# Perceiver cross-attention block with 4-bit dequantised LoRA layers and Fourier experts

A Trainium2 kernel in raw Bass, and a series of changes to it. Each change is traced through the code, then its result is given.

The kernel has three stages: `prologue` normalises `x` and makes the queries, `attention` walks 7 chunks of 896 keys over 8 key/value heads with a running maximum, and `tail` runs the output projection, the LoRA layers, the gated feed-forward part and the Fourier term. During attention the sync engine also streams quantised codes and scales, gpsimd and vector turn them into weight tiles, and 56 of the 58 tiles go to DRAM through `weights`. Context pieces pass through one staging buffer `ctx_st`: gpsimd rounds each into `ctx_hi`, subtracts to get `ctx_lo`, and its `ctx_split` increments let sync load the next piece. In `tail`, sync loads 44 pairs of weight tiles into the 13 slots of `wring`; the tensor engine streams 38 of them, and vector adds the six pairs 16 to 21 into `qkv_sum`. Every engine runs its own program, and explicit semaphores such as `w_in`, `w_used` and `qkv_summed` order the rest.

## The inputs

The reference program's inputs, by name, type and shape:

~~~text
x: float32 [1, 64, 512]
ctx_4096: float32 [1, 6272, 512]
L0_xattn_Wq: float32 [512, 4096]
L0_xattn_bq: float32 [4096]
L0_xattn_Wkv: float32 [512, 2048]
L0_xattn_bkv: float32 [2048]
L0_xattn_Wo: float32 [4096, 512]
L0_xattn_bo: float32 [512]
L0_attn_codes_attn: int32 [4, 512, 512]
L0_attn_scales_attn: float32 [4, 512, 8]
L0_attn_codes_gu: int32 [2, 1792, 512]
L0_attn_scales_gu: float32 [2, 1792, 8]
L0_attn_codes_down: int32 [512, 1792]
L0_attn_scales_down: float32 [512, 28]
L0_attn_lora_A_h: float32 [6, 16, 512]
L0_attn_lora_A_down: float32 [16, 1792]
L0_attn_lora_B_attn: float32 [4, 512, 16]
L0_attn_lora_B_gu: float32 [2, 1792, 16]
L0_attn_lora_B_down: float32 [512, 16]
L0_ffn_W_base: float32 [512, 512]
L0_ffn_b_base: float32 [512]
L0_ffn_enc0: float32 [32, 512]
L0_ffn_enc1: float32 [8, 512]
L0_ffn_coefs0: float32 [3, 512, 32]
L0_ffn_coefs1: float32 [3, 512, 8]
L0_ffn_mask0: bool [3, 512, 32]
L0_ffn_mask1: bool [3, 512, 8]
~~~

## The kernel

This version passes the check below. Parts that the changes do not touch are left out, as marked.

~~~python
from contextlib import ExitStack
import numpy as np
import concourse.bass as bass
from concourse import mybir
ALU = mybir.AluOpType
ACT = mybir.ActivationFunctionType
AX_X = mybir.AxisListType.X
F32 = mybir.dt.float32
F32R = mybir.dt.float32r
I32 = mybir.dt.int32
U16 = mybir.dt.uint16
U8 = mybir.dt.uint8
P = 128
HID = 512
KT = HID // P
TOK = 64
KEYS = 6272
D = 128
NKV = 8
G = 4
NH = NKV * G
ROWS = G * TOK
RT = ROWS // P
CT = 7
CHUNK = CT * P
NCH = KEYS // CHUNK
HALF = CHUNK // 2
SCALE = float(1.0 / np.sqrt(D))
FFN = 1792
FT = FFN // P
RANK = 16
R0, R1, NEXP = 32, 8, 3
RR = R0 + R1
QBLK = 64
# ... lines 35 to 38 left out
TW = 512
ATT_TILES = 4 * KT
GU_COLS = 2 * FFN // TW
GU_TILES = KT * GU_COLS
NT = ATT_TILES + GU_TILES + FT
EXTRA = NT - NCH * NKV
HW = TW // 2
PIECE = CHUNK // 4
PIECES = KT * (CHUNK // PIECE)
PAIR_PIECES = (5, 5, 5, 1)
EPS = 1e-5
LOWEST = -3.0e38
def split_matmuls(nc, out, hi, lo, rhi, rlo, start=True, stop=True):
    nc.tensor.matmul(out, hi, rhi, start=start, stop=False)
    nc.tensor.matmul(out, hi, rlo, start=False, stop=False)
    return nc.tensor.matmul(out, lo, rhi, start=False, stop=stop)
def wait_apart(eng, sem, value, passed):
    eng.wait_ge(sem, value)
    eng.sem_inc(passed, 1)
def perceiver_block(nc, x, ctx_t, wq, bq, wkv, bk, bv, wo, bo, codes, scales, lora_a, lora_a_down, lora_b,
                    lora_b_down, w_base, b_base, enc, coefs, mask, fourier, ident_in, out):
    with ExitStack() as top:
        def sem(name):
            return top.enter_context(nc.semaphore(name))
        def sb(stack, name, shape, dt):
            return stack.enter_context(nc.sbuf_tensor(name, shape, dt))
        def psum(stack, name, shape):
            return stack.enter_context(nc.psum_tensor(name, shape, F32))
        weights = nc.dram_tensor("expanded_weights", [NT - EXTRA, P, TW], F32).ap()
        four_dram = nc.dram_tensor("folded_fourier", [RR, HID], F32).ap()
# ... lines 69 to 88 left out
def prologue(nc, ctx_t, x, wq, bq, wkv, bk, bv, coefs, mask, fourier, ident_in, ident, acc, denom, maxes, bv_sb,
             bk_sb, four_dram, wkv_hi, wkv_lo, q_hi, q_lo, ctx_hi, ctx_lo, sem, sb, psum):
    STAGES = 3
    WQ_SLOTS = 3
    NG = NH // 8
    CTX_LOADS = KT // 2
    with ExitStack() as st:
# ... lines 96 to 129 left out
        LOADS = KT + CTX_LOADS
        block = st.enter_context(nc.Block())
        @block.sync
        def _(sp):
            sp.dma_start(x_sb[:], x).then_inc(x_in, 16)
            sp.dma_start(ident[:], ident_in).then_inc(x_in, 16)
            for dst, src in ((bq_sb, bq), (bk_sb, bk), (bv_sb, bv)):
                sp.dma_start(dst[:], src).then_inc(vecs_in, 16)
            for g in range(NG * 2):
                if g >= WQ_SLOTS:
                    sp.wait_ge(q_psum, g - WQ_SLOTS + 1)
                sp.dma_start(wq_sb[:, g % WQ_SLOTS], wq[:, :, g * TW:(g + 1) * TW]).then_inc(
                    wq_in[g % WQ_SLOTS], 16)
            sp.wait_ge(folded_out, 1)
            sp.dma_start(four_dram, w_four[:]).then_inc(four_stored, 16)
            sp.wait_ge(four_stored, 16)
        @block.scalar
        def _(act):
            def load(n):
                src, place, _, _ = staged(n)
                act.dma_start(place, src).then_inc(stage_in[n % STAGES], 16)
            for n in range(STAGES):
                load(n)
            act.wait_ge(var_ready, 1)
            nc.scalar.activation(mv[:, 3:4], mv[:, 2:3], ACT.Sqrt).then_inc(std_ready, 1)
            for n in range(LOADS):
                _, place, hi, _ = staged(n)
                act.wait_ge(stage_in[n % STAGES], 16 * (n // STAGES + 1))
                nc.scalar.activation(hi, place, ACT.Copy).then_inc(stage_rounded, 1)
                if n >= 1 and n - 1 + STAGES < LOADS:
                    act.wait_ge(stage_split, n)
                    load(n - 1 + STAGES)
        @block.gpsimd
        def _(pool):
            pool.dma_start(co[:], coefs).then_inc(coef_in, 16)
            pool.dma_start(mk[:], mask).then_inc(coef_in, 16)
            pool.dma_start(four[:], fourier).then_inc(coef_in, 16)
            nc.gpsimd.memset(acc[:], 0.0)
            nc.gpsimd.memset(denom[:], 0.0)
            nc.gpsimd.memset(maxes[:], LOWEST)
            pool.wait_ge(coef_in, 48)
            nc.gpsimd.tensor_copy(cm[:], mk[:]).then_inc(masked, 1)
            pool.wait_ge(masked, 1)
            nc.gpsimd.tensor_tensor(cm[:], cm[:], co[:], ALU.mult).then_inc(masked, 1)
            pool.wait_ge(masked, 2)
            nc.gpsimd.tensor_tensor(ws[:], cm[:, :, 0, :], cm[:, :, 1, :], ALU.add).then_inc(masked, 1)
            pool.wait_ge(masked, 3)
            nc.gpsimd.tensor_tensor(ws[:], ws[:], cm[:, :, 2, :], ALU.add).then_inc(summed, 1)
        @block.vector
        def _(dve):
            dve.wait_ge(x_in, 32)
            nc.vector.bn_stats(stats[:], x_sb[:]).then_inc(ln_step, 1)
            dve.wait_ge(ln_step, 1)
            nc.vector.bn_aggr(mv[:, 0:2], stats[:]).then_inc(ln_step, 1)
            dve.wait_ge(ln_step, 2)
            nc.vector.tensor_scalar(mv[:, 2:3], mv[:, 1:2], EPS, None, ALU.add).then_inc(var_ready, 1)
            dve.wait_ge(std_ready, 1)
            nc.vector.reciprocal(mv[:, 2:3], mv[:, 3:4]).then_inc(ln_step, 1)
            dve.wait_ge(ln_step, 3)
            nc.vector.tensor_scalar(xhat[:], x_sb[:], mv[:, 0:1], mv[:, 2:3], ALU.subtract,
                                    ALU.mult).then_inc(xhat_ready, 1)
            dve.wait_ge(xt_psum, 1)
            nc.vector.tensor_copy(xt[:], p_x[:]).then_inc(xt_ready, 1)
            dve.wait_ge(vecs_in, 48)
            def split_stage(n):
                _, place, hi, lo = staged(n)
                dve.wait_ge(stage_rounded, n + 1)
                nc.vector.tensor_tensor(lo, place, hi.bitcast(F32), ALU.subtract).then_inc(stage_split, 1)
            def finish_queries(g):
                dve.wait_ge(q_psum, 2 * g + 2)
                heads = q_f[:, g % 2].rearrange("p (h t) -> p h t", h=8)
                nc.vector.tensor_tensor(heads, p_q[:, g % 2].rearrange("p (h t) -> p h t", h=8),
                                        bq_sb[:, 8 * g:8 * g + 8].unsqueeze(2).broadcast_to([P, 8, TOK]),
                                        ALU.add).then_inc(q_biased, 1)
                dve.wait_ge(q_biased, g + 1)
                two = slice(2 * g, 2 * g + 2)
                q3 = q_f[:, g % 2].rearrange("p (h r) -> p h r", h=2)
                nc.vector.tensor_copy(q_hi[:, two], q3).then_inc(q_rounded, 1)
                dve.wait_ge(q_rounded, g + 1)
                nc.vector.tensor_tensor(q_lo[:, two], q3, q_hi[:, two].bitcast(F32), ALU.subtract)
            for n in range(LOADS):
                split_stage(n)
                if n == 2:
                    finish_queries(0)
                    dve.wait_ge(folded, 1)
                    nc.vector.tensor_scalar(w_four[:], p_w[:], 0.5, None, ALU.mult).then_inc(folded_out, 1)
                elif n > 2:
                    finish_queries(n - 2)
        @block.tensor
        def _(pe):
            pe.wait_ge(xhat_ready, 1)
            for k in range(KT):
                t = nc.tensor.transpose(p_x[:, k, :], xhat[:, k * P:(k + 1) * P], ident[0:TOK, 0:TOK])
            t.then_inc(xt_psum, 1)
            pe.wait_ge(xt_ready, 1)
            for g in range(2 * NG):
                pe.wait_ge(wq_in[g % WQ_SLOTS], 16 * (g // WQ_SLOTS + 1))
                if g >= 4 and g % 2 == 0:
                    pe.wait_ge(q_biased, g // 2 - 1)
                for h in range(4):
                    col = (g % 2) * 4 * TOK + h * TOK
                    for k in range(KT):
                        m = nc.tensor.matmul(p_q[:, (g // 2) % 2, col:col + TOK],
                                             wq_sb[:, g % WQ_SLOTS, k, h * D:(h + 1) * D], xt[:, k, :],
                                             start=(k == 0), stop=(k == KT - 1))
                m.then_inc(q_psum, 1)
                if g == 1:
                    pe.wait_ge(summed, 1)
                    for k in range(KT):
                        m = nc.tensor.matmul(p_w[:], ws[:, k, :], four[:, k, :], start=(k == 0), stop=(k == KT - 1))
                    m.then_inc(folded, 1)
def attention(nc, ctx_t, codes, scales, weights, ident, acc, denom, maxes, bk_sb,
              wkv_hi, wkv_lo, q_hi, q_lo, even_hi, even_lo, sem, sb, psum):
    with ExitStack() as st:
# ... lines 244 to 285 left out
        NB = NCH * NKV
        KV_USES = CT + 4
        def v_use(s, h, t):
            return 2 + KV_USES * (4 * s + h // 2) + t
        def k_use(s, h, c):
            return 2 + KV_USES * (4 * s + h // 2) + CT + 2 * (h % 2) + c
        def v_bank(h, t):
            return (h // 2 + t) % 2
        def k_bank(h, c):
            return (h // 2 + 1 + c) % 2
        block = st.enter_context(nc.Block())
        @block.sync
        def _(sp):
            def load_ctx(s, piece, first=False):
                if not first:
                    sp.wait_ge(ctx_split, PIECES * (s - 1) + piece)
                k, q = piece // 4, piece % 4
                sp.dma_start(ctx_st[:], ctx_t[s, k, :, q * PIECE:(q + 1) * PIECE]).then_inc(ctx_in, 16)
            def codes_of(n, first=False):
                if not first:
                    sp.wait_ge(code_narrow, n)
                sp.dma_start(code[:], codes[n]).then_inc(code_in, 16)
            def scales_of(n, first=False):
                if not first:
                    sp.wait_ge(scaled, 2 * n)
                for b in range(2):
                    sp.dma_start(scale[b * QBLK:(b + 1) * QBLK, :],
                                 scales[n, b].partition_broadcast(QBLK)).then_inc(scale_in, 16)
            def tile_out(n):
                for b in range(2):
                    sp.wait_ge(scaled, 2 * n + b + 1)
                    sp.dma_start(weights[n, :, b * HW:(b + 1) * HW], leaf[:, b, 4, :]).then_inc(weight_out[b], 16)
            codes_of(0, True)
            scales_of(0, True)
            def chunk(s, last):
                piece = 0
                for pair in range(NKV // 2):
                    n = NKV * s + 2 * pair
                    start = isinstance(n, int) and n == 0
                    if not last:
                        load_ctx(s + 1, piece, start)
                    codes_of(n + 1)
                    if not start:
                        tile_out(n - 1)
                        scales_of(n)
                    if not (last and pair == NKV // 2 - 1):
                        codes_of(n + 2)
                    tile_out(n)
                    scales_of(n + 1)
                    for q in range(1, PAIR_PIECES[pair]):
                        if not last:
                            load_ctx(s + 1, piece + q)
                    piece += PAIR_PIECES[pair]
            chunk(0, False)
            with sp.Fori(1, NCH - 1) as s:
                chunk(s, False)
            chunk(NCH - 1, True)
            tile_out(NB - 1)
            for b in range(2):
                sp.wait_ge(weight_out[b], 16 * NB)
        @block.gpsimd
        def _(pool):
            def split_ctx(s, piece, half):
                n, k = PIECES * (s - 1) + piece, piece // 4
                keys = slice(piece % 4 * PIECE, (piece % 4 + 1) * PIECE)
                wait_apart(pool, ctx_in, 16 * (n + 1), pool_passed)
                nc.gpsimd.tensor_copy(ctx_hi[half][:, k, keys], ctx_st[:]).then_inc(ctx_rounded, 1)
                wait_apart(pool, ctx_rounded, n + 1, pool_passed)
                nc.gpsimd.tensor_tensor(ctx_lo[half][:, k, keys], ctx_st[:], ctx_hi[half][:, k, keys].bitcast(F32),
                                        ALU.subtract).then_inc(ctx_split, 1)
            def narrow(n, first=False):
                wait_apart(pool, code_in, 16 * (n + 1), pool_passed)
                if not first:
                    wait_apart(pool, bits_ready, n, pool_passed)
                nc.gpsimd.tensor_copy(code16[:], code[:]).then_inc(code_narrow, 1)
# ... lines 361 to 366 left out
            def low_leaves(n):
                wait_apart(pool, bits_ready, n + 1, pool_passed)
                if not (isinstance(n, int) and n == 0):
                    wait_apart(pool, scaled, 2 * n, pool_passed)
                for b in range(2):
                    leaves(b, 0, (0, 1, 2, 3))
# ... lines 373 to 384 left out
            narrow(0, True)
            def chunk(s, par, last):
                piece = 0
                for pair in range(NKV // 2):
# ... lines 389 to 414 left out
        def _(pe):
            def project_keys(use, bank, half, h, c, k):
                cols = slice(h * D, (h + 1) * D)
                keys = slice(c * HALF, (c + 1) * HALF)
# ... lines 419 to 433 left out
            def v_use_of(i, h):
                return 2 + ((i - (h % 2)) * KV_USES) // 2 if isinstance(i, int) else None
            def static_first(i):
                return isinstance(i, int) and i == 0
# ... lines 438 to 454 left out
            def scores(i, h, kuse, static):
                for c in range(2):
                    pe.wait_ge(kv_split, kuse + c + 1)
                    for r in range(RT):
# ... lines 459 to 464 left out
                        m.then_inc(scores_psum, 1)
            def values(s, h, half):
                for t in range(CT):
                    if t < 2:
# ... lines 469 to 477 left out
            def prev_values(s, h):
# ... lines 479 to 489 left out
                m.then_inc(o_psum, 1)
            def block_work(s, h, half, first, last):
                i = NKV * s + h
                first = first and h == 0
                last = last and h == NKV - 1
                kuse = 0 if first else k_use(s, h, 0) - 2 - (CT if h % 2 == 0 else 0)
                scores(i, h, kuse, first)
                if not first:
                    prev_values(s, h)
                if h % 2 == 0:
                    values(s, h, half)
                nh, nhalf = ((h + 1), half) if h + 1 < NKV else (0, 1 - half)
                if not last:
                    if nh == 0:
                        pe.wait_ge(ctx_split, PIECES * (s + 1))
                    pe.wait_ge(kv_split, k_use(s, h, 0) - 1)
                    pe.wait_ge(scores_out, 4 * i + 4)
                    for k in range(KT):
                        project_keys(None, k_bank(h, 0), nhalf, nh, 0, k)
                    if not first:
                        turn_output(i - 1)
                    turn_probs(i, 0, first)
                    pe.wait_ge(kv_split, k_use(s, h, 1) - 1)
                    project_keys(None, k_bank(h, 1), nhalf, nh, 1, 0)
                    turn_probs(i, 1, first)
                    project_keys(None, k_bank(h, 1), nhalf, nh, 1, 1)
                    project_keys(None, k_bank(h, 1), nhalf, nh, 1, 2)
                    turn_probs(i, 2, False)
                    project_keys(None, k_bank(h, 1), nhalf, nh, 1, 3)
                    turn_probs(i, 3, False)
                else:
                    turn_output(i - 1)
                    for c in range(4):
                        turn_probs(i, c, False)
# ... lines 524 to 535 left out
            for h in range(NKV):
                block_work(NCH - 1, h, 0, False, True)
            prev_values(NCH, 0)
            turn_output(NB - 1)
        @block.scalar
        def _(act):
            def round_kv(use, dst, src, bias=None):
                act.wait_ge(kv_psum, use + 1)
                nc.scalar.activation(dst, src, ACT.Identity, bias=0.0 if bias is None else bias).then_inc(kv_rounded, 1)
            def round_keys(use, bank, nh, c):
                round_kv(use, k_hi[:, c * HALF:(c + 1) * HALF], p_kv[:, bank, 0:HALF], bk_sb[:, nh:nh + 1])
            def round_probs(i, c):
                act.wait_ge(pt_psum, 4 * i + c + 1)
                n = min(2, CT - 2 * c)
                nc.scalar.activation(pt_hi[:, 2 * c:2 * c + n, :].rearrange("p t q -> p (t q)"),
                                     p_t[:, c % 2, 0:n * ROWS], ACT.Copy).then_inc(pt_rounded, 1)
            def output_out(i):
                act.wait_ge(o_psum, i + 1)
                nc.scalar.activation(o_t[:], p_o[:, 0:ROWS], ACT.Copy).then_inc(o_out, 1)
            def block_work(s, h, first, last):
                i = NKV * s + h
                par = h % 4
                act.wait_ge(max_ready, i + 1)
                nc.scalar.activation(alpha[:, par, :], drop[:], ACT.Exp).then_inc(alpha_ready, 1)
                for r in range(RT):
                    nc.scalar.activation(probs[:, r, :], probs[:, r, :], ACT.Exp, bias=negmax[:, r:r + 1],
                                         accum_out=rowsum[:, par, r:r + 1]).then_inc(exp_ready, 1)
                if not (first and h == 0):
                    output_out(i - 1)
                if h % 2 == 0:
                    for t in range(CT):
                        round_kv(v_use(s, h, t), v_hi[:, t], p_kv[:, v_bank(h, t), 0:2 * D])
                if last and h == NKV - 1:
                    for c in range(4):
                        round_probs(i, c)
                    return
                nh = (h + 1) % NKV
                round_keys(k_use(s, h, 0), k_bank(h, 0), nh, 0)
                for c in range(3):
                    round_probs(i, c)
                round_keys(k_use(s, h, 1), k_bank(h, 1), nh, 1)
                round_probs(i, 3)
            for c in range(2):
                round_keys(c, k_bank(NKV - 1, c), 0, c)
            for h in range(NKV):
                block_work(0, h, True, False)
            with act.Fori(1, NCH - 1) as s:
                for h in range(NKV):
                    block_work(s, h, False, False)
            for h in range(NKV):
                block_work(NCH - 1, h, False, True)
            output_out(NB - 1)
        @block.vector
        def _(dve):
            def split_kv(use, dst, src, hi, bias=None):
                dve.wait_ge(kv_rounded, use + 1)
                if bias is None:
                    nc.vector.tensor_tensor(dst, src, hi.bitcast(F32), ALU.subtract).then_inc(kv_split, 1)
                else:
                    nc.vector.scalar_tensor_tensor(dst, src, bias, hi.bitcast(F32), ALU.add,
                                                   ALU.subtract).then_inc(kv_split, 1)
            def split_keys(use, bank, nh, c):
                keys = slice(c * HALF, (c + 1) * HALF)
                split_kv(use, k_lo[:, keys], p_kv[:, bank, 0:HALF], k_hi[:, keys], bk_sb[:, nh:nh + 1])
            def split_probs(i, c):
                dve.wait_ge(pt_rounded, 4 * i + c + 1)
# ... lines 602 to 617 left out
            def score_stats(i, h):
# ... lines 619 to 625 left out
                dve.wait_ge(scores_out, 4 * i + 4)
                nc.vector.tensor_reduce(newmax[:], maxes[:, h], AX_X, ALU.max).then_inc(stat_step, 1)
                dve.wait_ge(stat_step, 2 * i + 1)
                nc.vector.tensor_scalar(negmax[:], newmax[:], -1.0, None, ALU.mult)
                nc.vector.tensor_tensor(drop[:], maxes[:, h, :, 0], newmax[:], ALU.subtract).then_inc(max_ready, 1)
                dve.wait_ge(max_ready, i + 1)
                nc.vector.tensor_copy(maxes[:, h, :, 0], newmax[:]).then_inc(stat_step, 1)
            def take_bits(n, first=False):
                dve.wait_ge(code_narrow, n + 1)
                if not (isinstance(n, int) and n == 0):
# ... lines 636 to 638 left out
                m.then_inc(bits_ready, 1)
            def take(b, bit, slot, other):
                return nc.vector.copy_predicated(leaf[:, b, slot, :], bit[:, b * HW:(b + 1) * HW], leaf[:, b, other, :])
            def low_by_bit1(n, b):
                wait_apart(dve, leaves_ready, 4 * n + 1 + b, dve_passed)
                take(b, bit1, 0, 1)
                take(b, bit1, 2, 3).then_inc(choice, 1)
            def low_by_bit2(n, b):
                wait_apart(dve, choice, 6 * n + 1 + b, dve_passed)
                take(b, bit2, 0, 2).then_inc(chosen, 1)
            def high_by_bit1(n, b):
                wait_apart(dve, leaves_ready, 4 * n + 3 + b, dve_passed)
                take(b, bit1, 1, 2)
                take(b, bit1, 3, 4).then_inc(choice, 1)
            def high_by_bit2(n, b):
                wait_apart(dve, choice, 6 * n + 3 + b, dve_passed)
                take(b, bit2, 1, 3).then_inc(choice, 1)
            def all_by_bit3(n, b):
                wait_apart(dve, choice, 6 * n + 5 + b, dve_passed)
                take(b, bit3, 0, 1).then_inc(chosen, 1)
            def both_halves(n, *choices):
                for choose in choices:
                    for b in range(2):
                        choose(n, b)
            def block_work(s, h, first, last):
                i = NKV * s + h
                score_stats(i, h)
                if not (first and h < 2):
                    add_output(i - 2, (h - 2) % NKV)
                if h % 2 == 0:
                    if not (first and h == 0):
                        both_halves(i - 1, high_by_bit1, high_by_bit2, all_by_bit3)
                    for t in range(CT):
                        split_kv(v_use(s, h, t), v_lo[:, t], p_kv[:, v_bank(h, t), 0:2 * D], v_hi[:, t])
                        if t == 0:
                            take_bits(i)
                        if t in (2, 3):
                            low_by_bit1(i, t - 2)
                        if t == 4:
                            both_halves(i, low_by_bit2)
                        if t == 6:
                            both_halves(i, high_by_bit1, high_by_bit2, all_by_bit3)
                else:
                    both_halves(i, low_by_bit1, low_by_bit2)
                if last and h == NKV - 1:
                    add_output(i - 1, (h - 1) % NKV)
                    for c in range(4):
                        split_probs(i, c)
                    return
                nh = (h + 1) % NKV
                split_keys(k_use(s, h, 0), k_bank(h, 0), nh, 0)
                for c in range(3):
                    split_probs(i, c)
                    if c == 1 and h % 2 == 0:
                        take_bits(i + 1)
                split_keys(k_use(s, h, 1), k_bank(h, 1), nh, 1)
                split_probs(i, 3)
# ... lines 696 to 706 left out
def tail(nc, codes, scales, wo, bo, weights, lora_a, lora_a_down, lora_b, lora_b_down, w_base, b_base, enc, out,
         ident, x, acc, denom, bv_sb, four_dram, sem, sb, psum):
    PAIRS = (NH + NT - EXTRA) // 2
    WB = 13
    XW = EXTRA * TW
    with ExitStack() as st:
# ... lines 713 to 749 left out
        x_code = sb(st, "x_code", [P, XW], I32)
        x_code16 = sb(st, "x_code16", [P, XW], U16)
        x_scale = sb(st, "x_scale", [P, XW], F32)
        x_bits = sb(st, "x_bits", [P, 4, XW], U16)
        x_base = sb(st, "x_base", [P, 8], F32)
        x_leaf = sb(st, "x_leaf", [P, 8, XW], F32)
        pb = [psum(st, f"pb{i}", [P, 512]) for i in range(8)]
        WO_BANK, TURN_BANK, RANK_BANK, QKV_BANK, DOWN_BANK = 2, 3, 4, 5, 7
        GU_BANKS = (5, 6)
        w_in = [sem(f"w_in{i}") for i in range(WB)]
        w_used, small_in, x_in = sem("w_used"), sem("small_in"), sem("extra_in")
        smalls = [(bo_sb[:], bo.partition_broadcast(TOK)), (x_sb[:], x), (la[:], lora_a), (lb_qkv[:], lora_b[0:3 * RANK, 0:HID]),
                  (lb_o[:], lora_b[3 * RANK:4 * RANK, 0:HID]), (lb_gu[:, 0, :], lora_b[4 * RANK:5 * RANK, :]),
                  (lb_gu[:, 1, :], lora_b[5 * RANK:6 * RANK, :]), (lad[:], lora_a_down), (lb_d[:], lora_b_down),
                  (bb_sb[:], b_base.partition_broadcast(TOK)), (en[:], enc), (w_four[:], four_dram), (wb[:], w_base)]
        SUMMED = range(NH // 2, NH // 2 + 3 * KT // 2)
        names = {}
        def step(name):
            if name not in names:
                names[name] = sem(name)
            return names[name]
        block = st.enter_context(nc.Block())
        @block.sync
        def _(sp):
            for n in range(PAIRS):
                if n >= WB:
                    old = n - WB
                    if old in SUMMED:
                        sp.wait_ge(step("qkv_summed"), max(1, old - SUMMED[0] - KT + 1))
                    else:
                        sp.wait_ge(w_used, old + 1 if old < SUMMED[0] else old + 1 - len(SUMMED))
                src = wo[2 * n:2 * n + 2] if 2 * n < NH else weights[2 * n - NH:2 * n - NH + 2]
                sp.dma_start(wring[:, n % WB], src.rearrange("t p c -> p t c")).then_inc(w_in[n % WB], 16)
            sp.wait_ge(step("final"), 1)
            sp.dma_start(out, res[:]).then_inc(step("stored"), 16)
            sp.wait_ge(step("stored"), 16)
        @block.gpsimd
        def _(pool):
            for e in range(EXTRA):
                tile = slice(e * TW, (e + 1) * TW)
                pool.dma_start(x_code[:, tile], codes[NT - EXTRA + e]).then_inc(x_in, 16)
                for b in range(2):
                    pool.dma_start(x_scale[b * QBLK:(b + 1) * QBLK, tile],
                                   scales[NT - EXTRA + e, b].partition_broadcast(QBLK)).then_inc(x_in, 16)
            for j in range(8):
                m = nc.gpsimd.memset(x_base[:, j:j + 1], NF4[2 * j])
            m.then_inc(step("leaf_bases"), 1)
            pool.wait_ge(x_in, 48 * EXTRA)
            nc.gpsimd.tensor_copy(x_code16[:], x_code[:]).then_inc(step("extra_narrow"), 1)
            pool.wait_ge(small_in, 16 * len(smalls))
            nc.gpsimd.tensor_tensor(x_bo[:], x_sb[:], bo_sb[:], ALU.add).then_inc(step("x_bo"), 1)
            pool.wait_ge(step("extra_chosen"), 1)
            nc.gpsimd.tensor_tensor(x_leaf[:, 1, :], x_leaf[:, 0, :], x_scale[:], ALU.mult).then_inc(
                step("extra_ready"), 1)
        @block.scalar
        def _(act):
            for dst, src in smalls:
                act.dma_start(dst, src).then_inc(small_in, 16)
            act.wait_ge(step("leaf_bases"), 1)
            act.wait_ge(step("extra_bits"), 1)
            for j in range(8):
                nc.scalar.activation(x_leaf[:, j, :], x_bits[:, 0, :], ACT.Identity, bias=x_base[:, j:j + 1],
                                     scale=NF4[2 * j + 1] - NF4[2 * j]).then_inc(step("extra_leaves"), 1)
            def root(n):
                act.wait_ge(step(f"variance{n}"), 1)
                nc.scalar.activation(mv[:, n, 3:4], mv[:, n, 2:3], ACT.Sqrt).then_inc(step(f"deviation{n}"), 1)
            root(0)
            for c in range(GU_COLS):
                act.wait_ge(step("gu_psum"), c + 1)
                if c >= 2:
                    act.wait_ge(step("one_plus"), c - 1)
                nc.scalar.activation(gate[:, c % 2, 0], pb[GU_BANKS[c % 2]][0:TOK, 0:2 * P], ACT.Exp,
                                     scale=-1.0).then_inc(step("exp_gate"), 1)
            root(1)
        @block.vector
        def _(dve):
# ... lines 826 to 831 left out
            for h in range(NKV):
                dve.wait_ge(step("attn_turned"), h + 1)
                nc.vector.tensor_scalar(ot[:, h, :], pb[h % 2][:, 0:ROWS], bv_sb[:, h:h + 1], None,
                                        ALU.add).then_inc(step("attn_t"), 1)
            dve.wait_ge(step("extra_narrow"), 1)
            for bit in range(4):
                m = nc.vector.tensor_scalar(x_bits[:, bit, :], x_code16[:], 1 << bit, None, ALU.bitwise_and)
            m.then_inc(step("extra_bits"), 1)
            half = KT // 2
            for n in range(half):
                pairs = [NH // 2 + j * half + n for j in range(3)]
                for p in pairs[:2]:
                    dve.wait_ge(w_in[p % WB], 16 * (p // WB + 1))
                dst = qkv_sum[:, 2 * n:2 * n + 2]
                nc.vector.tensor_tensor(dst, wring[:, pairs[0] % WB], wring[:, pairs[1] % WB], ALU.add).then_inc(
                    step("q_k_summed"), 1)
            for n in range(half):
                p = NH // 2 + 2 * half + n
                dst = qkv_sum[:, 2 * n:2 * n + 2]
                dve.wait_ge(step("q_k_summed"), n + 1)
                dve.wait_ge(w_in[p % WB], 16 * (p // WB + 1))
                nc.vector.tensor_tensor(dst, dst, wring[:, p % WB], ALU.add).then_inc(step("qkv_summed"), 1)
            def take(bit, slot, other):
                return nc.vector.copy_predicated(x_leaf[:, slot, :], x_bits[:, bit, :], x_leaf[:, other, :])
            for j in range(0, 8, 2):
                dve.wait_ge(step("extra_leaves"), j + 2)
                m = take(1, j, j + 1)
            m.then_inc(step("by_bit1"), 1)
            dve.wait_ge(step("by_bit1"), 1)
            for j in range(0, 8, 4):
                m = take(2, j, j + 2)
            m.then_inc(step("by_bit2"), 1)
            dve.wait_ge(step("by_bit2"), 1)
            take(3, 0, 4).then_inc(step("extra_chosen"), 1)
            dve.wait_ge(step("x_bo"), 1)
            dve.wait_ge(w_used, NH // 2)
            nc.vector.tensor_tensor(xa[:], pb[WO_BANK][0:TOK, :], x_bo[:], ALU.add).then_inc(step("rows0"), 1)
            def norm(n, rows, dst):
                dve.wait_ge(step(f"rows{n}"), 1)
                nc.vector.bn_stats(stats[:, n], rows).then_inc(step(f"moments{n}"), 1)
                dve.wait_ge(step(f"moments{n}"), 1)
                nc.vector.bn_aggr(mv[:, n, 0:2], stats[:, n]).then_inc(step(f"mean{n}"), 1)
                dve.wait_ge(step(f"mean{n}"), 1)
                nc.vector.tensor_scalar(mv[:, n, 2:3], mv[:, n, 1:2], EPS, None, ALU.add).then_inc(step(f"variance{n}"), 1)
                dve.wait_ge(step(f"deviation{n}"), 1)
                nc.vector.reciprocal(mv[:, n, 2:3], mv[:, n, 3:4]).then_inc(step(f"inverse{n}"), 1)
                dve.wait_ge(step(f"inverse{n}"), 1)
                nc.vector.tensor_scalar(dst, rows, mv[:, n, 0:1], mv[:, n, 2:3], ALU.subtract,
                                        ALU.mult).then_inc(step(f"normed{n}"), 1)
            def turned(name, dst, bank):
                dve.wait_ge(step(f"{name}_turned"), 1)
                nc.vector.tensor_copy(dst[:], bank[:, 0:KT * TOK].rearrange("p (k t) -> p k t", k=KT)).then_inc(
                    step(f"{name}_t"), 1)
            norm(0, xa[:], z[:])
            turned("z", zt, pb[TURN_BANK])
            dve.wait_ge(step("low_qkv"), 1)
            nc.vector.tensor_copy(e_qkv[:], pb[RANK_BANK][0:3 * RANK, 0:TOK]).then_inc(step("e_qkv"), 1)
            dve.wait_ge(step("qkv_psum"), 1)
            nc.vector.tensor_scalar(av[:], pb[QKV_BANK][0:TOK, :], 1.0 / 3.0, None, ALU.mult).then_inc(step("av"), 1)
            turned("a", at, pb[TURN_BANK])
            dve.wait_ge(step("low_o"), 1)
            nc.vector.tensor_copy(e_small[:, 0], pb[RANK_BANK][0:RANK, 0:TOK]).then_inc(step("e_o"), 1)
            dve.wait_ge(step("o_psum_t"), 1)
            nc.vector.tensor_tensor(y[:], pb[WO_BANK][0:TOK, :], z[:], ALU.add).then_inc(step("y"), 1)
            turned("y", yt, pb[TURN_BANK])
            dve.wait_ge(step("low_gu"), 2)
            nc.vector.tensor_copy(e_small[:, 1:3], pb[RANK_BANK][0:RANK, 0:2 * TOK].rearrange(
                "p (j t) -> p j t", j=2)).then_inc(step("e_gu"), 1)
            nc.vector.tensor_tensor(y_xa[:], y[:], xa[:], ALU.add).then_inc(step("y_plus_xa"), 1)
            def gated_t(c):
                dve.wait_ge(step("h_turned"), c + 1)
                nc.vector.tensor_copy(ht[:, 2 * c:2 * c + 2, :],
                                      pb[c % 2][:, 0:2 * TOK].rearrange("p (k t) -> p k t", k=2)).then_inc(
                    step("h_t"), 1)
            for c in range(GU_COLS):
                bank = pb[GU_BANKS[c % 2]]
                dve.wait_ge(step("exp_gate"), c + 1)
                nc.vector.tensor_scalar(gate[:, c % 2, 1], gate[:, c % 2, 0], 1.0, None, ALU.add).then_inc(
                    step("one_plus"), 1)
                dve.wait_ge(step("one_plus"), c + 1)
                nc.vector.reciprocal(gate[:, c % 2, 2], gate[:, c % 2, 1]).then_inc(step("sigmoid"), 1)
                dve.wait_ge(step("sigmoid"), c + 1)
                nc.vector.tensor_tensor(gate[:, c % 2, 3], gate[:, c % 2, 2], bank[0:TOK, 0:2 * P],
                                        ALU.mult).then_inc(step("silu"), 1)
                dve.wait_ge(step("silu"), c + 1)
# ... lines 917 to 926 left out
            dve.wait_ge(step("d_psum"), 1)
            nc.vector.tensor_tensor(xb[:], pb[DOWN_BANK][0:TOK, :], y_xa[:], ALU.add).then_inc(step("rows1"), 1)
            norm(1, xb[:], z2[:])
            nc.vector.tensor_tensor(sums[:], xb[:], bb_sb[:], ALU.add).then_inc(step("with_bb"), 1)
            turned("z2", z2t, pb[TURN_BANK])
            dve.wait_ge(step("low_f"), 1)
            nc.vector.tensor_copy(e_f[:], pb[RANK_BANK][0:RR, 0:TOK]).then_inc(step("e_f"), 1)
            dve.wait_ge(step("f_psum"), 1)
            dve.wait_ge(step("with_bb"), 1)
            nc.vector.tensor_tensor(res[:], pb[WO_BANK][0:TOK, :], sums[:], ALU.add).then_inc(step("final"), 1)
        @block.tensor
        def _(pe):
            used = [0]
            def stream(dst, lhs, first, last=False):
                n = used[0]
                used[0] += 1
                pe.wait_ge(w_in[n % WB], 16 * (n // WB + 1))
                for j in range(2):
                    m = nc.tensor.matmul(dst, lhs[j], wring[:, n % WB, j], start=(first and j == 0),
                                         stop=(last and j == 1))
                m.then_inc(w_used, 1)
            def turn(name, src, dst):
                for k in range(KT):
                    m = nc.tensor.transpose(dst[:, k * TOK:(k + 1) * TOK], src[:, k * P:(k + 1) * P],
                                            ident[0:TOK, 0:TOK])
                m.then_inc(step(f"{name}_turned"), 1)
            def into_rank(dst, lhs, rhs, name):
                for k in range(len(lhs)):
                    m = nc.tensor.matmul(dst, lhs[k], rhs[k], start=(k == 0), stop=(k == len(lhs) - 1))
                m.then_inc(step(name), 1)
            wo_psum, qkv_psum = pb[WO_BANK][0:TOK, :], pb[QKV_BANK][0:TOK, :]
            down_psum = pb[DOWN_BANK][0:TOK, :]
            for h in range(NKV):
                pe.wait_ge(step("divided"), h + 1)
                if h >= 2:
                    pe.wait_ge(step("attn_t"), h - 1)
                for r in range(RT):
                    m = nc.tensor.transpose(pb[h % 2][:, r * P:(r + 1) * P], acc[:, h, r, :], ident[:])
                m.then_inc(step("attn_turned"), 1)
            for n in range(NH // 2):
                h = 2 * n
                pe.wait_ge(step("attn_t"), h // G + 1)
                stream(wo_psum, [ot[:, h // G, (h % G + j) * TOK:(h % G + j + 1) * TOK] for j in range(2)], n == 0,
                       n == NH // 2 - 1)
            pe.wait_ge(step("qkv_summed"), KT // 2)
            used[0] += 3 * KT // 2
            pe.wait_ge(step("normed0"), 1)
            turn("z", z, pb[TURN_BANK])
            pe.wait_ge(small_in, 16 * len(smalls))
            pe.wait_ge(step("z_t"), 1)
            into_rank(pb[RANK_BANK][0:3 * RANK, 0:TOK], [la[:, k, 0:3 * RANK] for k in range(KT)],
                      [zt[:, k] for k in range(KT)], "low_qkv")
            for k in range(KT):
                nc.tensor.matmul(qkv_psum, zt[:, k], qkv_sum[:, k], start=(k == 0), stop=False)
            pe.wait_ge(step("e_qkv"), 1)
            nc.tensor.matmul(qkv_psum, e_qkv[:], lb_qkv[:], start=False, stop=True).then_inc(step("qkv_psum"), 1)
            pe.wait_ge(step("av"), 1)
            turn("a", av, pb[TURN_BANK])
            pe.wait_ge(step("a_t"), 1)
            into_rank(pb[RANK_BANK][0:RANK, 0:TOK], [la[:, k, 3 * RANK:4 * RANK] for k in range(KT)],
                      [at[:, k] for k in range(KT)], "low_o")
            for n in range(KT // 2):
                stream(wo_psum, [at[:, 2 * n + j] for j in range(2)], n == 0)
            pe.wait_ge(step("e_o"), 1)
            nc.tensor.matmul(wo_psum, e_small[:, 0], lb_o[:], start=False, stop=True).then_inc(step("o_psum_t"), 1)
            pe.wait_ge(step("y"), 1)
            turn("y", y, pb[TURN_BANK])
# ... lines 994 to 1031 left out
            pe.wait_ge(step("e_d"), 1)
            nc.tensor.matmul(down_psum, e_small[:, 3], lb_d[:], start=False, stop=True).then_inc(step("d_psum"), 1)
            pe.wait_ge(step("normed1"), 1)
            turn("z2", z2, pb[TURN_BANK])
# ... lines 1036 to 1040 left out
            pe.wait_ge(step("e_f"), 1)
            nc.tensor.matmul(wo_psum, e_f[:], w_four[:], start=False, stop=True).then_inc(step("f_psum"), 1)
def fourier_matrix(n):
    t = np.arange(n)
# ... lines 1045 to 1051 left out
def kernel(**inputs):
# ... lines 1053 to 1057 left out
    def k_tiles(m):
        return m.reshape(-1, P, m.shape[1]).transpose(1, 0, 2)
    def weight_tiles(m):
        o, i = m.shape
        return m.T.reshape(i // P, P, o // TW, TW).transpose(0, 2, 1, 3).reshape(-1, P, TW)
    def scale_tiles(m):
        o, b = m.shape
        return m.T.reshape(b // 2, 2, o // TW, TW).transpose(0, 2, 1, 3).reshape(-1, 2, TW)
    def all_tiles(f, att, gate_up, down):
        both = gate_up.reshape(2, GU_COLS, TW // 2, -1).transpose(1, 0, 2, 3).reshape(GU_COLS, TW, -1)
        return _np.concatenate([f(m) for m in att] + [f(m) for m in both] + [f(down)])
# ... lines 1069 to 1102 left out
    for name, m in laid.items():
        m = _np.ascontiguousarray(m)
        arrays[f"in_{name}"] = m
        args.append(nc.dram_tensor(f"in_{name}", m.shape, _mybir.dt.from_np(m.dtype), kind="ExternalInput").ap())
    args.append(nc.dram_tensor("out_x", (TOK, HID), _mybir.dt.float32, kind="ExternalOutput").ap())
# ... lines 1108 to 1111 left out
~~~

## The check

Each version is built for the chip and then run in the instruction-level simulator with its race detector on. The run must end, and the outputs must be finite and agree with the reference within bounds. A version can fail by a data race (a PSUM bank conflict among them), a semaphore race, a deadlock, NaN or inf, wrong values, a read of memory that it has not written, or a refusal by the build. The simulator fills memory that was never written with NaN and refuses most reads of bytes that still belong to an earlier tile.

## Change 1, to the kernel above

~~~diff
--- before.py
+++ after.py
@@ -762,7 +762,6 @@
                   (lb_o[:], lora_b[3 * RANK:4 * RANK, 0:HID]), (lb_gu[:, 0, :], lora_b[4 * RANK:5 * RANK, :]),
                   (lb_gu[:, 1, :], lora_b[5 * RANK:6 * RANK, :]), (lad[:], lora_a_down), (lb_d[:], lora_b_down),
                   (bb_sb[:], b_base.partition_broadcast(TOK)), (en[:], enc), (w_four[:], four_dram), (wb[:], w_base)]
-        SUMMED = range(NH // 2, NH // 2 + 3 * KT // 2)
         names = {}
         def step(name):
             if name not in names:
@@ -773,11 +772,7 @@
         def _(sp):
             for n in range(PAIRS):
                 if n >= WB:
-                    old = n - WB
-                    if old in SUMMED:
-                        sp.wait_ge(step("qkv_summed"), max(1, old - SUMMED[0] - KT + 1))
-                    else:
-                        sp.wait_ge(w_used, old + 1 if old < SUMMED[0] else old + 1 - len(SUMMED))
+                    sp.wait_ge(w_used, n - WB + 1)
                 src = wo[2 * n:2 * n + 2] if 2 * n < NH else weights[2 * n - NH:2 * n - NH + 2]
                 sp.dma_start(wring[:, n % WB], src.rearrange("t p c -> p t c")).then_inc(w_in[n % WB], 16)
             sp.wait_ge(step("final"), 1)
~~~

In `tail`, the sync engine's wait before it refills a `wring` slot becomes `w_used >= n - WB + 1` for every pair, and `SUMMED` and the `qkv_summed` wait go. Two things are to be checked: whether `w_used` reaches the awaited count only after vector's sums have read the slot's old pair, and whether `w_used` reaches that count without needing a pair not yet loaded.

Vector reads pairs 16 to 21: each `q_k_summed` addition takes two slots, and each `qkv_summed` addition takes one behind a wait for `q_k_summed`. The 16 `wo` streams bring `w_used` to 16. The tensor engine then executes `pe.wait_ge(step("qkv_summed"), KT // 2)`, a wait for 2, and only its next stream, pair 22, makes the count 17. Sync refills the slots of pairs 16 to 21 at `n` = 29 to 34, behind waits for 17 to 22, so all six pairs have been read. Pairs 0 to 15 have their exact count, and from pair 22 on the wait asks for six streams more than the old pair's own.

After `used[0] += 3 * KT // 2`, a count c above 16 belongs to pair c + 5. A wait for `n - WB + 1` therefore needs pair n - 7 from `n` = 29, and pair n - 13 below that. Both are issued earlier in the same loop; the largest wait, 31 at `n` = 43, needs pair 36. Pairs 16 to 21 load behind counts 4 to 9, which pairs 3 to 8 supply. No load waits for itself or a later one.

Verdict: it passes the check.

Result: the version passed the check.

## Change 2, to the kernel above

~~~diff
--- before.py
+++ after.py
@@ -845,24 +845,21 @@
                 dst = qkv_sum[:, 2 * n:2 * n + 2]
                 nc.vector.tensor_tensor(dst, wring[:, pairs[0] % WB], wring[:, pairs[1] % WB], ALU.add).then_inc(
                     step("q_k_summed"), 1)
-            for n in range(half):
-                p = NH // 2 + 2 * half + n
-                dst = qkv_sum[:, 2 * n:2 * n + 2]
-                dve.wait_ge(step("q_k_summed"), n + 1)
-                dve.wait_ge(w_in[p % WB], 16 * (p // WB + 1))
-                nc.vector.tensor_tensor(dst, dst, wring[:, p % WB], ALU.add).then_inc(step("qkv_summed"), 1)
             def take(bit, slot, other):
                 return nc.vector.copy_predicated(x_leaf[:, slot, :], x_bits[:, bit, :], x_leaf[:, other, :])
-            for j in range(0, 8, 2):
-                dve.wait_ge(step("extra_leaves"), j + 2)
-                m = take(1, j, j + 1)
-            m.then_inc(step("by_bit1"), 1)
-            dve.wait_ge(step("by_bit1"), 1)
-            for j in range(0, 8, 4):
-                m = take(2, j, j + 2)
-            m.then_inc(step("by_bit2"), 1)
-            dve.wait_ge(step("by_bit2"), 1)
-            take(3, 0, 4).then_inc(step("extra_chosen"), 1)
+            def extra_by_bit1():
+                for j in range(0, 8, 2):
+                    dve.wait_ge(step("extra_leaves"), j + 2)
+                    m = take(1, j, j + 1)
+                m.then_inc(step("by_bit1"), 1)
+            def extra_by_bit2():
+                dve.wait_ge(step("by_bit1"), 1)
+                for j in range(0, 8, 4):
+                    m = take(2, j, j + 2)
+                m.then_inc(step("by_bit2"), 1)
+            def extra_by_bit3():
+                dve.wait_ge(step("by_bit2"), 1)
+                take(3, 0, 4).then_inc(step("extra_chosen"), 1)
             dve.wait_ge(step("x_bo"), 1)
             dve.wait_ge(w_used, NH // 2)
             nc.vector.tensor_tensor(xa[:], pb[WO_BANK][0:TOK, :], x_bo[:], ALU.add).then_inc(step("rows0"), 1)
@@ -883,14 +880,22 @@
                 nc.vector.tensor_copy(dst[:], bank[:, 0:KT * TOK].rearrange("p (k t) -> p k t", k=KT)).then_inc(
                     step(f"{name}_t"), 1)
             norm(0, xa[:], z[:])
+            for n in range(half):
+                p = NH // 2 + 2 * half + n
+                dst = qkv_sum[:, 2 * n:2 * n + 2]
+                dve.wait_ge(step("q_k_summed"), n + 1)
+                dve.wait_ge(w_in[p % WB], 16 * (p // WB + 1))
+                nc.vector.tensor_tensor(dst, dst, wring[:, p % WB], ALU.add).then_inc(step("qkv_summed"), 1)
             turned("z", zt, pb[TURN_BANK])
             dve.wait_ge(step("low_qkv"), 1)
             nc.vector.tensor_copy(e_qkv[:], pb[RANK_BANK][0:3 * RANK, 0:TOK]).then_inc(step("e_qkv"), 1)
+            extra_by_bit1()
             dve.wait_ge(step("qkv_psum"), 1)
             nc.vector.tensor_scalar(av[:], pb[QKV_BANK][0:TOK, :], 1.0 / 3.0, None, ALU.mult).then_inc(step("av"), 1)
             turned("a", at, pb[TURN_BANK])
             dve.wait_ge(step("low_o"), 1)
             nc.vector.tensor_copy(e_small[:, 0], pb[RANK_BANK][0:RANK, 0:TOK]).then_inc(step("e_o"), 1)
+            extra_by_bit2()
             dve.wait_ge(step("o_psum_t"), 1)
             nc.vector.tensor_tensor(y[:], pb[WO_BANK][0:TOK, :], z[:], ALU.add).then_inc(step("y"), 1)
             turned("y", yt, pb[TURN_BANK])
@@ -898,6 +903,7 @@
             nc.vector.tensor_copy(e_small[:, 1:3], pb[RANK_BANK][0:RANK, 0:2 * TOK].rearrange(
                 "p (j t) -> p j t", j=2)).then_inc(step("e_gu"), 1)
             nc.vector.tensor_tensor(y_xa[:], y[:], xa[:], ALU.add).then_inc(step("y_plus_xa"), 1)
+            extra_by_bit3()
             def gated_t(c):
                 dve.wait_ge(step("h_turned"), c + 1)
                 nc.vector.tensor_copy(ht[:, 2 * c:2 * c + 2, :],
~~~

In `tail`'s vector program, the second `qkv_sum` additions move behind `norm(0, ...)`, and the `x_leaf` selections become three functions called later, between other steps. Two things are to be checked: whether everything `norm(0, ...)` waits for can arrive without `qkv_summed`, and whether `extra_by_bit1`, `extra_by_bit2` and `extra_by_bit3` run in order, with `extra_chosen` signalled before any wait that depends on it.

`rows0` needs `x_bo`, which gpsimd signals ahead of its `extra_chosen` wait, and `w_used` at 16. Those 16 streams use pairs 0 to 15, loaded behind counts of 3 or less. `deviation0` comes from scalar's `root(0)`, behind eight leaf activations that need `leaf_bases` and `extra_bits`, and vector signals `extra_bits` before its sums. Sync first waits for `qkv_summed` at `n` = 29, while pairs 20 and 21, read by the moved additions, load behind counts 8 and 9. So `norm(0, ...)` finishes without `qkv_summed`. The additions then stand ahead of `turned("z", ...)`, so the tensor engine's wait ahead of `turn("z", ...)` is met.

Vector calls the three functions in order; `extra_by_bit2` waits for `by_bit1` and `extra_by_bit3` for `by_bit2`. The steps before and between the calls serve z, a and y. The extra codes are tiles 56 and 57, which `all_tiles` places in the down matrix, tiles 44 to 57. The down product follows the gated values that `gated_t` copies, and `gated_t` is defined after `extra_by_bit3()`. `extra_chosen` is thus signalled before that product's inputs exist.

Verdict: it passes the check.

Result: the version passed the check.

## Change 3, to the kernel above

~~~diff
--- before.py
+++ after.py
@@ -552,7 +552,14 @@
             def output_out(i):
                 act.wait_ge(o_psum, i + 1)
                 nc.scalar.activation(o_t[:], p_o[:, 0:ROWS], ACT.Copy).then_inc(o_out, 1)
-            def block_work(s, h, first, last):
+            def round_ctx(s, h, par, q, last):
+                if last or q >= PAIR_PIECES[h // 2]:
+                    return
+                piece = sum(PAIR_PIECES[:h // 2]) + q
+                act.wait_ge(ctx_in, 16 * (PIECES * s + piece + 1))
+                keys = slice(piece % 4 * PIECE, (piece % 4 + 1) * PIECE)
+                nc.scalar.activation(ctx_hi[1 - par][:, piece // 4, keys], ctx_st[:], ACT.Copy).then_inc(ctx_rounded, 1)
+            def block_work(s, h, half, first, last):
                 i = NKV * s + h
                 par = h % 4
                 act.wait_ge(max_ready, i + 1)
@@ -565,25 +572,37 @@
                 if h % 2 == 0:
                     for t in range(CT):
                         round_kv(v_use(s, h, t), v_hi[:, t], p_kv[:, v_bank(h, t), 0:2 * D])
+                        if t == 0:
+                            round_ctx(s, h, half, 0, last)
+                else:
+                    round_ctx(s, h, half, 3, last)
                 if last and h == NKV - 1:
                     for c in range(4):
                         round_probs(i, c)
                     return
                 nh = (h + 1) % NKV
                 round_keys(k_use(s, h, 0), k_bank(h, 0), nh, 0)
-                for c in range(3):
+                for c in range(2):
                     round_probs(i, c)
+                if h % 2 == 0:
+                    round_ctx(s, h, half, 1, last)
                 round_keys(k_use(s, h, 1), k_bank(h, 1), nh, 1)
-                round_probs(i, 3)
+                for c in range(2, 4):
+                    round_probs(i, c)
+                round_ctx(s, h, half, 2 if h % 2 == 0 else 4, last)
             for c in range(2):
                 round_keys(c, k_bank(NKV - 1, c), 0, c)
             for h in range(NKV):
-                block_work(0, h, True, False)
-            with act.Fori(1, NCH - 1) as s:
+                block_work(0, h, 0, True, False)
+            with act.Fori(0, NCH // 2 - 1) as s2:
                 for h in range(NKV):
-                    block_work(s, h, False, False)
+                    block_work(2 * s2 + 1, h, 1, False, False)
+                for h in range(NKV):
+                    block_work(2 * s2 + 2, h, 0, False, False)
             for h in range(NKV):
-                block_work(NCH - 1, h, False, True)
+                block_work(NCH - 2, h, 1, False, False)
+            for h in range(NKV):
+                block_work(NCH - 1, h, 0, False, True)
             output_out(NB - 1)
         @block.vector
         def _(dve):
~~~

In `attention`, the scalar engine gains `round_ctx`, which rounds `ctx_st` pieces into `ctx_hi` and increments `ctx_rounded`, and its chunk loop is unrolled by two to know the half. Two things are to be checked: whether each `ctx_hi` piece has one writer and one `ctx_rounded` increment, counting gpsimd's `split_ctx`, and whether `ctx_split` lets sync reload `ctx_st` only after `round_ctx` has read it.

Gpsimd's `split_ctx` still copies each piece into `ctx_hi[half][:, k, keys]`, increments `ctx_rounded`, waits for `n + 1` and subtracts. `round_ctx` now writes the same piece from scalar and increments `ctx_rounded` too; its five values of `q`, cut by `PAIR_PIECES` (5, 5, 5, 1), give 16 more increments a chunk. Gpsimd's target still counts one per piece. If scalar is first at piece 0, its increment meets the wait for 1. Once both have rounded piece 0, the count is 2, which already meets piece 1's wait. The Trainium skill's page "GPSIMD Engine Reference" states that completion gates only what waits on the instruction's semaphore. The subtraction therefore reads `ctx_hi` without waiting for gpsimd's own copy: a data race.

`ctx_split` is incremented by gpsimd's subtraction alone, and `load_ctx` waits for nothing else of this piece. Scalar's wait on `ctx_in` stays met after a reload, so a late `round_ctx` can put the next piece's values into the old place. That is a second fault, which could corrupt data on a chip. For a given piece the subtraction precedes the reload it permits, so its race is met first.

Verdict: it fails with a data race.

Result: the version failed with a data race.

~~~text
RaceCondition: Single-core race (core 0)
READ(ctx_odd_hi) without proper synchronization with prior op WRITE(ctx_odd_hi) which is Pool instruction #37, but this READ is only synchronized with Pool instructions through #33.
Prior Instruction I-969 :  PL TensorCopy out=[dt.float32r@ctx_odd_hi_set:[[3584, 128], [1, 224]]] in=[dt.float32@ctx_st_set:[[224, 128], [1, 224]]]  update:S[ctx_rounded]++1
Current Instruction I-972 :  PL TensorTensor out=[dt.float32r@ctx_odd_lo_set:[[3584, 128], [1, 224]]] in=[dt.float32@ctx_st_set:[[224, 128], [1, 224]], dt.float32@ctx_odd_hi_set:[[3584, 128], [1, 224]]] op=AluOpType.subtract  update:S[ctx_split]++1
~~~
